# A change to a kernel

A Trainium2 kernel in Tile. Each change is traced through the code before it is run; then its result is given, and at the end why.

## The inputs

From the reference program:

~~~python
kernel_name = 'mk_xattn_ffn_d2_seqx_r4_1a9d7b'
~~~

The reference program's inputs, by name, type and shape:

~~~text
x: float32 [4, 512, 512]
ctx_1024: float32 [4, 512, 256]
L0_xattn_in_proj_w: float32 [512, 256]
L0_xattn_conv_w: float32 [512, 4]
L0_xattn_conv_b: float32 [512]
L0_xattn_x_proj_w: float32 [48, 512]
L0_xattn_dt_proj_w: float32 [512, 16]
L0_xattn_dt_proj_b: float32 [512]
L0_xattn_A_log: float32 [512, 16]
L0_xattn_D: float32 [512]
L0_ffn_gate_weight: float32 [64, 512]
L0_ffn_gate_up_proj: float32 [64, 384, 512]
L0_ffn_down_proj: float32 [64, 512, 192]
L0_ffn_similarity: float32 [64, 64]
L1_xattn_Wq: float32 [512, 2048]
L1_xattn_Wk: float32 [256, 2048]
L1_xattn_Wv: float32 [256, 2048]
L1_xattn_Wo: float32 [2048, 512]
L1_xattn_gq: float32 [128]
L1_xattn_gk: float32 [128]
L1_ffn_w1: float32 [2048, 512]
L1_ffn_w2: float32 [512, 2048]
~~~

## The kernel

This version passes the check below. Parts that the changes do not touch are left out, as marked.

~~~python
from contextlib import ExitStack
import concourse.bass as bass
import concourse.tile as tile
from concourse import mybir
from concourse._compat import with_exitstack
from concourse.masks import make_identity
F32 = mybir.dt.float32
F16 = mybir.dt.float16
BF16 = mybir.dt.bfloat16
I16 = mybir.dt.int16
I32 = mybir.dt.int32
U32 = mybir.dt.uint32
# ... lines 13 to 17 left out
P = 128
B, S, DM = 4, 512, 512
NT = B * S // P
NC = DM // P
CTX = 256
EPS = 1e-5
DS, DC, DR = 16, 4, 16
NG = 4
E, TOPK, SEL, FI = 64, 8, 4, 192
THRESH = 0.5
FL = FI - P
ROOMS = ((352, 2), (328, 4), (312, 8), (300, 12), (292, 16), (284, 24), (276, 30), (268, 36),
         (264, 40), (256, 46), (248, 54), (240, 58), (232, E))
THREE = 40
LESS = [(m - less, end) for (m, end), less in zip(ROOMS, [m for m, _ in ROOMS[1:]] + [0])]
ROOM = [next(m for m, end in ROOMS if i < end) for i in range(E)]
BASE = [2 * i + min(i, THREE) for i in range(E + 1)]
ROWS = [sum(ROOM[:i]) for i in range(E + 1)]
NB = BASE[E]
# ... lines 37 to 43 stand in the diff
class Common:
    def __init__(self, tc, pool):
        nc = tc.nc
        self.tc, self.nc, self.pool = tc, nc, pool
        self.ident = pool.tile([P, P], F32, name="ident")
        make_identity(nc, self.ident)
        self.ones = pool.tile([P, P], F32, name="ones")
        nc.vector.memset(self.ones, 1.0)
        self.half = pool.tile([P, 1], F32, name="mhalf")
        nc.vector.memset(self.half, -0.5)
    def gains(self, w):
        nc, pool = self.nc, self.pool
        g = pool.tile([HD, 2], F32, name="gains")
        nc.gpsimd.dma_start(g[:, 0:1], w["gq"])
        nc.gpsimd.dma_start(g[:, 1:2], w["gk"])
        self.gkq = pool.tile([HD, 1], F32, name="gkq")
        nc.gpsimd.tensor_tensor(self.gkq, g[:, 0:1], g[:, 1:2], ALU.mult)
        nc.gpsimd.tensor_scalar(self.gkq, self.gkq, HD ** -0.5, None, ALU.mult)
def rsqrt(nc, pool, out, v, tag):
    shape = list(out.shape)
    r = pool.tile(shape, F32, name=f"rs_r_{tag}", tag=f"rs_r_{tag}")
    t = pool.tile(shape, F32, name=f"rs_t_{tag}", tag=f"rs_t_{tag}")
    nc.scalar.activation(t, v, AF.Sqrt)
    nc.vector.reciprocal(r, t)
    nc.vector.tensor_tensor(t, r, r, ALU.mult)
    nc.vector.tensor_tensor(t, t, v, ALU.mult)
    nc.vector.tensor_scalar(t, t, -0.5, 1.5, ALU.mult, ALU.add)
    nc.vector.tensor_tensor(out, r, t, ALU.mult)
def layernorm_stats(nc, pool, xs, tag):
    n = len(xs)
    mv = pool.tile([P, n, 2], F32, name=f"mv_{tag}", tag=f"mv_{tag}")
    for i, x in enumerate(xs):
# ... lines 76 to 81 left out
    rsqrt(nc, pool, rstd, ve, tag)
    return mv, rstd
class Plan:
    def __init__(self):
        self.steps, self.count, self.now = [], 0, 0
    def at(self, time, f, *a):
        self.steps.append((time, self.count, f, a))
# ... lines 89 to 95 left out
class Stats:
    def __init__(self, cm, x_all, pool, work):
        self.cm, self.x_all, self.work = cm, x_all, work
# ... lines 99 to 101 left out
    def tile(self, t):
        nc = self.cm.nc
        st = self.work.tile([P, 6], F32, name="s_st")
        nc.vector.bn_stats(st, self.x_all[:, t, :])
        nc.vector.bn_aggr(self.mv[t // NC][:, t % NC, :], st)
# ... lines 107 to 113 left out
class Gate:
    W = E + SEL
    def __init__(self, cm, x_all, w, dr, const, work, rows, turned, psum, stats):
        self.cm, self.x_all, self.dr, self.stats = cm, x_all, dr, stats
# ... lines 118 to 121 left out
        self.four = const.tile([P, TOPK], F32, name="four")
        nc.vector.memset(self.four, 2.0)
        self.s = {}
    def norm(self, t):
        nc = self.nc
        b, i = divmod(t, NC)
        xn = self.s[t] = self.rows.tile([P, DM], F32, name="g_xn")
        nc.scalar.activation(xn, self.x_all[:, t, :], AF.Identity,
                             bias=self.stats.nmr[b][:, i:i + 1],
                             scale=self.stats.rstd[b][:, i:i + 1])
        nc.sync.dma_start(self.dr["xn"][t * P:(t + 1) * P, :], xn)
    def turn(self, t):
# ... lines 134 to 176 left out
def ssm_phase(ctx, cm, x_all, w, kv, router_stats):
    tc, nc = cm.tc, cm.nc
    pool = {n: ctx.enter_context(tc.tile_pool(name=f"a_p{n}", bufs=n)) for n in (1, 2, 3, 4, 5, 6)}
    cp = ctx.enter_context(tc.tile_pool(name="a_const", bufs=1))
    small = ctx.enter_context(tc.tile_pool(name="a_small", bufs=2))
    dp = ctx.enter_context(tc.tile_pool(name="a_dram", bufs=1, space=DRAM))
    ps = ctx.enter_context(tc.tile_pool(name="a_ps", bufs=1, space=PSUM))
    py = ctx.enter_context(tc.tile_pool(name="a_py", bufs=1, space=PSUM))
    pda = ctx.enter_context(tc.tile_pool(name="a_pda", bufs=2, space=PSUM))
    KC = CTX // P
    NP = DS // 2
# ... lines 188 to 218 left out
    for at, rows_ in ((slice(0, DR), slice(0, DR)), (slice(R // 2, R), slice(DR, DR + 2 * DS))):
# ... lines 220 to 253 left out
            nc.tensor.matmul(pin, winT[:, k, c * P:(c + 1) * P], s["ctx"][:, k, DC - 1:],
                             start=k == 0, stop=k == KC - 1)
    def take_conv_0(c):
# ... lines 257 to 262 left out
        nc.scalar.activation(u, pin, AF.Identity, bias=vecs["conv_b"][:, c:c + 1],
                             scale=vecs["conv_w"][:, c, DC - 1:])
# ... lines 265 to 275 left out
    def fold(c):
        t = wsc[c] = pool[3].tile([P, DC, CTX], F32, name="wsc", tag="dBu" if c < 3 else "hc")
        for j in range(DC):
            scale = vecs["conv_w"][:, c, j:j + 1]
# ... lines 280 to 316 left out
    def silu_gz(b):
        s = st[b]
        for c in range(NC):
            gz = pool[5].tile([P, S], F32, name="gz")
            nc.scalar.activation(gz, x_all[:, b * NC + c, :], AF.Silu, bias=s["nmr"][:, c:c + 1],
                                 scale=s["rstd"][:, c:c + 1])
# ... lines 323 to 333 left out
        for name, row in (("bb", g * NG), ("cb", DS + g * NG)):
# ... lines 335 to 374 left out
    def load_wv(n):
        g = n // (S // P) % (H // HG)
        cols = slice(g * HG * HD, (g + 1) * HG * HD)
# ... lines 378 to 382 left out
        at = slice(DC - 1 + kc * P, DC - 1 + (kc + 1) * P)
        for k in range(KC):
            nc.tensor.matmul(pv, st[b]["ctx"][:, k, at], Wv[:, k, :], start=k == 0,
                             stop=k == KC - 1)
# ... lines 387 to 400 left out
    def decays(q, early=False):
        if q < len(seq) and q not in dAs:
# ... lines 403 to 405 left out
            for j in range(2):
                n = 2 * i + j
                nc.scalar.activation(dAs[q][:, j, :], st[b]["delta"][c], AF.Exp,
                                     scale=negA[:, c, n:n + 1])
# ... lines 410 to 436 left out
    def direct(b, c):
        st[b]["Du"] = pool[1].tile([P, S], F32, name="Du")
        nc.scalar.activation(st[b]["Du"], st[b]["u"][c], AF.Copy, scale=vecs["D"][:, c:c + 1])
# ... lines 440 to 450 left out
        t = pool[1].tile([P, NC, P], F32, name="yg")
# ... lines 452 to 498 left out
    keys = Keys(cm, w, kv, cm.k_small, lambda n: pool[1].tile([P, S], F32, name=f"k_{n}",
                                                              tag={"sq": "e", "kT": "wt"}[n]),
                key_bank, lambda b: (st[b]["ctx"], DC - 1))
# ... lines 502 to 578 left out
    for q, (b, c, i) in enumerate(seq):
# ... lines 580 to 585 left out
        if i == 3:
            direct(b, c)
# ... lines 588 to 595 left out
        late = 6 if c == NC - 1 or q < NP else 1
        if i == late + 1:
# ... lines 598 to 600 left out
        if i == late:
# ... lines 602 to 633 left out
def moe_phase(ctx, cm, x_all, w, kv, dr, router_stats, out):
    tc, nc = cm.tc, cm.nc
    keep = ctx.enter_context(tc.tile_pool(name="b_keep", bufs=1))
    dp = ctx.enter_context(tc.tile_pool(name="b_dram", bufs=1, space=DRAM))
    y_dram = dp.tile([ROWS[E], DM], F32, name="y_dram")
    z_dram = dp.tile([NOV * P, DM], F32, name="z_dram")
    r = dict(wk=keep.tile([P, NT, TOPK], F32, name="wk"),
             pos=keep.tile([P, NT, TOPK], I32, name="pos"),
# ... lines 642 to 646 left out
    tern = Ternary(cm, keep, w)
    late = ctx.enter_context(tc.tile_pool(name="b_late", bufs=1))
    with ExitStack() as es:
        more = es.enter_context(tc.tile_pool(name="b_more", bufs=1))
        keys = Keys(cm, w, kv, cm.k_small, None, None, None)
        with tc.manual_schedule(), tc.tile_pool(name="e_w", bufs=4) as wp:
            ex = Experts(cm, w, dr, y_dram, r, wp)
            route(cm, x_all, w, dr, router_stats, r, more, late, keys, ex)
            ctx_k = ex.run(tern, more, late, keys, kv)
        many = nc.values_load(r["many"][0:1, 0:1], min_val=0, max_val=NOV)
# ... lines 657 to 663 stand in the diff
    for t in range(NT):
        for k in range(TOPK):
            combine_slot(cm, gp, x_all, y_dram, wk, pos, t, k)
def combine_slot(cm, pool, x_all, y_dram, wk, pos, t, k):
    nc = cm.nc
    yg = gather(nc, pool, "yg", DM, y_dram[:, :], pos[:, t, k:k + 1])
    nc.vector.scalar_tensor_tensor(x_all[:, t, :], yg, wk[:, t, k:k + 1], x_all[:, t, :],
                                   ALU.mult, ALU.add)
@with_exitstack
def route(ctx, cm, x_all, w, dr, router_stats, r, more, late, keys, ex):
    tc, nc = cm.tc, cm.nc
    cp = ctx.enter_context(tc.tile_pool(name="r_const", bufs=1))
    p2 = ctx.enter_context(tc.tile_pool(name="r_p2", bufs=2))
    p3 = ctx.enter_context(tc.tile_pool(name="r_p3", bufs=3))
    ps = ctx.enter_context(tc.tile_pool(name="r_ps", bufs=1, space=PSUM))
    pt2 = ctx.enter_context(tc.tile_pool(name="r_pt", bufs=2, space=PSUM))
    pl1 = ctx.enter_context(tc.tile_pool(name="r_pl", bufs=1, space=PSUM))
    vec, gp, act, pe = nc.vector, nc.gpsimd, nc.scalar, nc.tensor
    plan = Plan()
    LOW, SL = 11, TOPK
# ... lines 684 to 687 left out
    def iota(shape, name, pattern, mult=0, dtype=I32, long=False):
        t = late.tile(shape, dtype, name=name, tag="hq") if long else cp.tile(shape, dtype, name=name)
        gp.iota(t, pattern=pattern, base=0, channel_multiplier=mult)
        return t
    def cast(t, name, dtype=F32):
        f = c[name] = cp.tile(list(t.shape), dtype, name=name)
# ... lines 694 to 704 left out
    def made(name, shape, pattern, mult=0, dtype=F32):
# ... lines 706 to 719 left out
    router = Gate(cm, x_all, w, dr, cp, p2, p3, pt2, pl1, router_stats)
    nc.sync.dma_start(sim, w["similarity"])
    k_ctx = cp.tile([P, CTX // P, S], F32, name="k_ctx")
    nc.sync.dma_start(k_ctx, w["ctxT"][:, S:2 * S].rearrange("(k p) s -> p k s", p=P))
    keys.load(H // 2, H, late, "hid")
    keys.row = lambda n: cp.tile([P, S], F32, name=f"k_{n}")
    keys.psum = lambda shape, name: pl1.tile(shape, F32, name=name, tag="k")
    keys.ctx = lambda b: (k_ctx, 0)
    heads = list(range(H // 2, H))
    def some_key():
        keys.task(1, heads.pop(0))
    m48 = r["m48"] = more.tile([P, NT, 2, E], F16, name="m48")
    mT = late.tile([E, NT, P], F16, name="mT", tag="Th")
# ... lines 733 to 735 left out
    def count(t):
# ... lines 737 to 740 left out
        h, i = divmod(t, HALF)
# ... lines 742 to 808 left out
        at = slice(h * HALF, (h + 1) * HALF)
# ... lines 810 to 816 left out
        at = slice(h * HALF, (h + 1) * HALF)
        v = p2.tile([P, HALF, TOPK], I32, name="v")
        vec.tensor_scalar(v, top[:, at, :], -1.0, None, ALU.add)
        for out, op, by in ((col, ALU.arith_shift_right, 7), (lin, ALU.bitwise_and, P - 1)):
# ... lines 821 to 834 left out
        act.activation(ot, ol, AF.Copy, scale=c["tok"][:, t:t + 1])
        c["ot", t], c["ob", t] = ot, ob
    def tokens(t):
        if t == 0:
            c["list"] = pt2.tile([P, 3 * E], F32, name="plist", tag="pt")
# ... lines 840 to 854 left out
        ks = cp.tile([E, E], F32, name="keys")
# ... lines 856 to 859 left out
        c["at"] = cp.tile([E, E], F16, name="at")
        vec.tensor_scalar(c["at"], c["e"][0:E, :], place, None, ALU.is_equal)
# ... lines 862 to 867 left out
    def to_places():
# ... lines 869 to 875 left out
        pk = ps.tile([P, 3, E], F32, name="ptok", tag="big1")
# ... lines 877 to 899 left out
    for t in range(2):
        ahead("norm", t)
        ahead("turn", t)
# ... lines 903 to 905 left out
    for t in range(0, NT, 2):
        ahead("turn", t + 2)
# ... lines 908 to 912 left out
        ahead("turn", t + 3)
# ... lines 914 to 965 left out
    plan.run()
    assert not heads
class Keys:
    KC = CTX // P
    KB = S // P
    def __init__(self, cm, w, kv, small, row, psum, ctx, direct=None):
        self.cm, self.nc, self.w, self.kv = cm, cm.nc, w, kv
        self.small, self.row, self.psum, self.ctx, self.direct = small, row, psum, ctx, direct
# ... lines 974 to 980 stand in the diff
                                   self.w["Wk"][:, cols].rearrange("(k p) e -> p k e", p=P))
        for h in range(h0, h1):
            self.wk[h] = t[:, :, (h - h0) * HD:(h - h0 + 1) * HD]
    def task(self, b, h):
        ctx, at = self.ctx(b)
        pk = self.psum([HD, S], "pk")
        for k in range(self.KC):
            self.nc.tensor.matmul(pk, self.wk[h][:, k, :], ctx[:, k, at:at + S], start=k == 0,
                                  stop=k == self.KC - 1)
        self.pk = b, h, pk
    def evict(self, vec=None):
# ... lines 992 to 1004 stand in the diff
            return
        i, sq = self.sq
        pss = self.psum([P, self.KB], "kpss")
        for j in range(self.KB):
            self.nc.tensor.matmul(pss[:, j:j + 1], sq[:, j * P:(j + 1) * P], self.cm.ones[:, 0:1],
                                  start=True, stop=True)
        self.sq, self.pss = None, (i, pss)
    def take(self):
        if self.pss is None:
            return
        i, pss = self.pss
# ... lines 1016 to 1022 stand in the diff
        self.pss = None
def gather(nc, pool, name, width, table, index):
    n = index.shape[0]
    t = pool.tile([P, width], F32, name=name)
    nc.gpsimd.indirect_dma_start(out=t[0:n, :], out_offset=None, in_=table,
                                 in_offset=bass.IndirectOffsetOnAxis(ap=index, axis=0))
    return t
class Expert:
    def __init__(self, cm, wp, sp, yp, ps, pg, po, w, xn_dram):
        self.cm, self.nc = cm, cm.nc
        self.wp, self.sp, self.yp, self.ps, self.pg, self.po = wp, sp, yp, ps, pg, po
        self.w, self.xn_dram = w, xn_dram
    def load(self, widx, toks):
        s = {}
        self.load_rows(s, toks)
        self.load_weights(s, widx)
        return s
    def load_rows(self, s, toks):
        s["n"] = [t.shape[0] for t in toks]
        s["xg"] = [gather(self.nc, self.wp, f"xg{min(j, 1)}", DM, self.xn_dram[:, :], t)
                   for j, t in enumerate(toks)]
# ... lines 1044 to 1049 left out
    def turn_x(self, s, j):
# ... lines 1051 to 1082 left out
    def down(self, s, outs):
        nc, n, h, wd, W = self.nc, s["n"], s["h"], s["wd"], DM // 2
        rows = [slice(j * P, j * P + m) for j, m in enumerate(n)]
        halves = slice(0, FL), slice(FL, P)
        narrow = len(n) == 3 and n[2] <= P // 2
        wide = n[:2] if narrow else n
        pos = [self.po.tile([P, DM], F32, name="po") for _ in n]
        for j, m in enumerate(wide):
            nc.tensor.matmul(pos[j][0:m, :], h[:, 0, rows[j]], wd[:, 0, :], start=True, stop=False)
        if narrow:
            parts = [(pos[2][i * FL:i * FL + n[2], 0:W], slice(i * W, (i + 1) * W))
                     for i in range(2)]
            for out, at in parts:
                nc.tensor.matmul(out, h[:, 0, rows[2]], wd[:, 0, at], start=True, stop=False)
            for (out, at), half in zip(parts, halves):
                nc.tensor.matmul(out, h[half, 1, rows[2]], wd[half, 1, at], start=False, stop=True)
        for j, m in enumerate(wide):
            half = halves[j % 2]
            nc.tensor.matmul(pos[j][0:m, :], h[half, 1, rows[j]], wd[half, 1, :], start=False,
                             stop=True)
        for j, (m, out) in enumerate(zip(n, outs)):
            yo = self.yp.tile([P, DM], F32, name="yo")
            if narrow and j == 2:
                for (po, at), half, copy in zip(parts, halves,
# ... lines 1107 to 1110 left out
            else:
                (nc.scalar.copy if j == 1 else nc.vector.tensor_copy)(yo[0:m, :], pos[j][0:m, :])
                nc.sync.dma_start(out, yo[0:m, :])
class Experts:
    def __init__(self, cm, w, dr, y_dram, r, wp):
        self.cm, self.w, self.dr, self.y_dram, self.r, self.wp = cm, w, dr, y_dram, r, wp
# ... lines 1117 to 1126 left out
    def run(self, tern, more, late, keys, kv):
        with ExitStack() as es:
            return self.run_in(es, tern, more, late, keys, kv)
    def run_in(self, ctx, tern, more, late, keys, kv):
        cm, ex, st = self.cm, self.ex, self.st
        tc = cm.tc
        ex.sp = ctx.enter_context(tc.tile_pool(name="e_s", bufs=2))
        ex.yp = ctx.enter_context(tc.tile_pool(name="e_y", bufs=3))
        ex.ps = ctx.enter_context(tc.tile_pool(name="e_ps", bufs=2, space=PSUM))
        ex.pg = ctx.enter_context(tc.tile_pool(name="e_pg", bufs=3, space=PSUM))
        ex.po = ctx.enter_context(tc.tile_pool(name="e_po", bufs=3, space=PSUM))
        tp = ctx.enter_context(tc.tile_pool(name="e_t", bufs=2))
        kp = ctx.enter_context(tc.tile_pool(name="e_k", bufs=1))
        key_list, ctx_k = key_tasks(keys, self.w, kp, late, ex.ps)
        slots, norms = slot_tasks(cm, self.dr, kv, self.r, more, ex.ps)
        tasks = slots + tern.tasks(tp, ex.ps) + norms
# ... lines 1143 to 1147 left out
        for i in range(E + 2):
# ... lines 1149 to 1151 left out
            for m in range(3):
                if 1 <= i <= E:
                    ex.gate_up(st[i - 1], m)
                if i < E:
                    ex.turn_x(st[i], m)
            if i >= 2 and key_list:
                key_list.pop(0)()
            if i >= 2:
                ends = list(range(ROWS[i - 2], ROWS[i - 1], P)) + [ROWS[i - 1]]
                ex.down(st[i - 2], [self.y_dram[r0:r1, :] for r0, r1 in zip(ends, ends[1:])])
                while tasks and done < (i - 1) * many / QUOTA:
                    tasks.pop(0)()
                    done += 1
            keys.squares()
        assert not tasks and not key_list
# ... lines 1167 to 1195 stand in the diff
    vec, gp, act, pe = nc.vector, nc.gpsimd, nc.scalar, nc.tensor
    c = {}
    codes, chosen = r["codes"], r["chosen"]
    wt = r["weights"] = pool.tile([P, NT, E], F32, name="wt")
    tmp = pool.tile([P, NT, E], F32, name="slot_tmp")
    LOW = 11
    top = pool.tile([P, NT, TOPK], F32, name="slot_top")
    def rooms():
        place, room, nov = r["place"], r["room"], r["nov"]
        t = pool.tile([E, 1], F32, name="s_t")
        for n, (less, end) in enumerate(LESS):
            out = room if n == 0 else t
            vec.tensor_scalar(out, place, float(end), float(less), ALU.is_lt, ALU.mult)
# ... lines 1209 to 1214 left out
        first = c["first"] = pool.tile([E, 1], F32, name="s_first")
        for n, (less, end) in enumerate(LESS):
            out = first if n == 0 else t
            vec.tensor_scalar(out, place, float(end), float(less), ALU.min, ALU.mult)
            if n > 0:
                vec.tensor_tensor(first, first, t, ALU.add)
# ... lines 1221 to 1226 left out
        vec.tensor_tensor(first, first, e, ALU.subtract)
# ... lines 1228 to 1231 left out
    def row(name):
        d = pool.tile([E, E], F32, name="s_diag")
        vec.tensor_scalar(d, cm.ident[0:E, 0:E], c[name], None, ALU.mult)
        pp = ps.tile([P, E], F32, name="prow", tag="pt")
        pe.matmul(pp, cm.ones[0:E, :], d, start=True, stop=True)
        c[name] = pool.tile([P, E], F32, name=f"s_{name}_row")
        vec.tensor_copy(c[name], pp)
    def load():
        nc.sync.dma_start(wt, dr["z"][:, :, 0, 0:E].rearrange("t p e -> p t e"))
# ... lines 1241 to 1249 left out
    def remap(q):
        at = slice(q * NC, (q + 1) * NC)
# ... lines 1252 to 1260 left out
    def inside(n):
# ... lines 1262 to 1265 left out
        elif n == 2:
            vec.tensor_tensor(codes, codes, bmid(c["first"], NT), ALU.add)
# ... lines 1268 to 1279 left out
            vec.tensor_reduce(r["wk"][:, :, k:k + 1], tmp, AX.X, ALU.add)
# ... lines 1281 to 1283 left out
        vec.tensor_tensor(r["wk"], r["wk"], f, ALU.mult)
        vec.tensor_scalar(f, top, -1.0, 0.0, ALU.add, ALU.max)
        vec.tensor_copy(r["pos"], f)
    KB = S // P
    late = {b * H + h for b, h in KEYS_LATE}
    cols = []
# ... lines 1290 to 1295 left out
    def key_norms(step):
        if step == 0:
            c["rk"] = pool.tile([P, n], F32, name="krk")
# ... lines 1299 to 1324 left out
def rest(ctx, cm, x_all, w, xn_dram, z_dram, r, many):
    tc, nc = cm.tc, cm.nc
    vec, gp = nc.vector, nc.gpsimd
    cp = ctx.enter_context(tc.tile_pool(name="o_const", bufs=1))
    p2 = ctx.enter_context(tc.tile_pool(name="o_p2", bufs=2))
    shape = [P, NT, TOPK]
    def iota(shape, name, pattern, mult=0, dtype=F32):
# ... lines 1332 to 1344 left out
    with tc.tile_pool(name="o_ps", bufs=1, space=PSUM) as ps:
# ... lines 1346 to 1373 left out
        ef, inner, over, wo, row = (cp.tile(shape, F32, name=f"o_{n}")
# ... lines 1375 to 1396 left out
        pos = cp.tile(shape, I32, name="o_pos")
# ... lines 1398 to 1400 left out
        parts = []
        for name, op, by in (("blk", ALU.arith_shift_right, 7), ("lin", ALU.bitwise_and, P - 1)):
# ... lines 1403 to 1408 left out
        for t in range(NT):
            for k in range(TOPK):
                ob = p2.tile([P, NOV], F16, name="o_ob")
                vec.tensor_scalar(ob, iota_b16, parts[0][:, t, k:k + 1], None, ALU.is_equal)
                ol = p2.tile([P, P], F16, name="o_ol")
                vec.tensor_scalar(ol, iota_p16, parts[1][:, t, k:k + 1], tokf[:, t:t + 1],
                                  ALU.is_equal, ALU.mult)
                nc.tensor.matmul(ptok, ol, ob, start=t == 0 and k == 0,
                                 stop=t == NT - 1 and k == TOPK - 1)
# ... lines 1418 to 1431 left out
    ps = ctx.enter_context(tc.tile_pool(name="o_eps", bufs=1, space=PSUM))
    pg = ctx.enter_context(tc.tile_pool(name="o_pg", bufs=3, space=PSUM))
    ex = Expert(cm, wp, wp, wp, ps, pg, ps, w, xn_dram)
    with tc.For_i(0, many, 1) as i:
        at = wp.tile([P, 2], I32, name="o_at")
        vec.tensor_copy(at[:, 0:1], tok[:, bass.ds(i, 1)])
        vec.tensor_copy(at[:, 1:2], widx[:, bass.ds(i, 1)])
        s = ex.load(at[:, 1:2], [at[:, 0:1]])
        ex.turn_x(s, 0)
# ... lines 1441 to 1443 left out
    combine(cm, x_all, z_dram, wo, pos)
class Ternary:
    def __init__(self, cm, keep, w):
        self.cm, self.w = cm, w
# ... lines 1448 to 1452 left out
    def tasks(self, pool, ps):
        cm, nc = self.cm, self.cm.nc
        L = NC * DH // (2 * NC)
        def load(n, c):
            t = pool.tile([P, L], F32, name="wf")
            if n == 0:
                nc.sync.dma_start(t, self.w["w1T"][c // 2 * P:(c // 2 + 1) * P,
                                                   c % 2 * L:(c % 2 + 1) * L])
            else:
                k = L // DM
                src = self.w["w2T"].rearrange("(k p) o -> p k o", p=P)
                nc.sync.dma_start(t.rearrange("p (k o) -> p k o", k=k),
                                  src[:, c * k:(c + 1) * k, :])
            return t
        loads = [(n, c) for n in range(2) for _ in range(2) for c in range(2 * NC)]
        ready = []
        def fetch():
            if loads:
                ready.append(load(*loads.pop(0)))
        def add(n, c):
            nc.vector.tensor_reduce(self.part[n][:, c:c + 1], ready.pop(0), AX.X, ALU.add,
                                    apply_absolute_value=True)
            fetch()
# ... lines 1476 to 1482 left out
        def round_(n, c):
# ... lines 1484 to 1486 left out
            nc.scalar.activation(self.out[n][:, c * L:(c + 1) * L], t, AF.Copy, bias=-MAGIC)
            fetch()
        nc.vector.tensor_copy(self.identb, cm.ident)
        calls = [(fetch,), (fetch,)]
        for n in range(2):
            calls += [(add, n, c) for c in range(2 * NC)] + [(mean, n)]
            calls += [(round_, n, c) for c in range(2 * NC)]
        return [lambda f=f, a=a: f(*a) for f, *a in calls]
def quantize(nc, out, t, scale):
# ... lines 1496 to 1502 stand in the diff
    pmm = ctx.enter_context(tc.tile_pool(name="c_pmm", bufs=3, space=PSUM))
    psc = ctx.enter_context(tc.tile_pool(name="c_psc", bufs=2, space=PSUM))
    ptr = ctx.enter_context(tc.tile_pool(name="c_ptr", bufs=2, space=PSUM))
    pav = ctx.enter_context(tc.tile_pool(name="c_pav", bufs=1, space=PSUM))
    W4 = HG * HD
    KB = S // P
    NG4 = H // HG
    half = pool[1].tile([P, HG], F32, name="half")
    nc.vector.memset(half, -0.5)
    groups = [(b, g) for b in range(B) for g in range(NG4)]
    heads = [(b, g, h) for b, g in groups for h in range(HG)]
    xnTs, st = {}, {}
    ks, vs, eTs, oTs, es = {}, {}, {}, {}, {}
    rows = [(t, k) for t in range(NT) for k in range(TOPK)]
    ygs = []
    def fetch(n, into=None):
        for _ in range(n):
            t, k = rows.pop(0)
            yg = pool[4].tile([P, DM], F32, name="yg") if into is None else into
            nc.gpsimd.indirect_dma_start(
                out=yg, out_offset=None, in_=y_dram[:, :],
                in_offset=bass.IndirectOffsetOnAxis(ap=pos[:, t, k:k + 1], axis=0))
            ygs.append((yg, t, k))
    def add(n):
        for _ in range(n):
            yg, t, k = ygs.pop(0)
            nc.vector.scalar_tensor_tensor(x_all[:, t, :], yg, wk[:, t, k:k + 1], x_all[:, t, :],
                                           ALU.mult, ALU.add)
    def stats(t, name):
        sts = small.tile([P, 6], F32, name=f"st_{name}")
        nc.vector.bn_stats(sts, x_all[:, t, :])
        mv = small.tile([P, 2], F32, name=f"mv_{name}")
        nc.vector.bn_aggr(mv, sts)
        ve = small.tile([P, 1], F32, name=f"ve_{name}")
        nc.gpsimd.tensor_scalar(ve, mv[:, 1:2], EPS, None, ALU.add)
        rstd = small.tile([P, 1], F32, name=f"rstd_{name}")
        nc.gpsimd.tensor_tensor(rstd, ve, half[:, 0:1], ALU.pow)
        st[name, t] = mv, rstd
    def normed(t, name):
        mv, rstd = st.pop((name, t))
        xn = st[name, t] = pool[1].tile([P, DM], F32, name=f"xn_{name}")
        nc.vector.tensor_scalar(xn, x_all[:, t, :], mv[:, 0:1], rstd, ALU.subtract, ALU.mult)
        return xn
    def turn_x(t):
# ... lines 1547 to 1552 left out
    def load_q(j):
# ... lines 1554 to 1559 left out
    def load_o(b, g):
        s = st[b, g]
        s["Wo"] = pool[2].tile([P, HG, DM], F32, name="Wo")
        nc.sync.dma_start(s["Wo"], w["Wo"][g * W4:(g + 1) * W4, :].rearrange("(h p) e -> p h e",
                                                                             p=P))
    def load_kv(n):
        if n < len(heads):
            b, g, h = heads[n]
            kT = pool[3].tile([HD, S], F32, name="kT")
            nc.sync.dma_start(kT, kv["k"][b, g * HG + h])
            rk = pool[2].tile([HD, S], F32, name="rk")
            first = (b * H + g * HG + h) * KB
            r = kv["r"][first:first + KB, :].rearrange("n p -> (n p)")
            nc.sync.dma_start(rk, r.unsqueeze(0).to_broadcast([HD, S]))
# ... lines 1574 to 1583 stand in the diff
        pq = pmm.tile([P, HG, HD], F32, name="pq", tag="pmm")
        for c in range(NC):
            nc.tensor.matmul(pq.rearrange("p h d -> p (h d)"), xnTs[b * NC + i][:, c, :],
                             s["Wq"][:, c, :], start=c == 0, stop=c == NC - 1)
        sq = pool[1].tile([P, HG, HD], F32, name="sq")
        nc.scalar.activation(sq, pq, AF.Square)
        s["q"] = pq, sq
    def norm_q(b, g):
        pq, sq = st[b, g]["q"]
        ms = small.tile([P, HG], F32, name="qms")
        nc.vector.tensor_reduce(ms, sq, AX.X, ALU.add)
        rq = small.tile([P, HG], F32, name="rq")
        nc.gpsimd.tensor_scalar(ms, ms, 1.0 / HD, EPS, ALU.mult, ALU.add)
        nc.gpsimd.tensor_tensor(rq, ms, half, ALU.pow)
        st[b, g]["q"] = pq, rq
    def scale_q(b, g):
        pq, rq = st[b, g]["q"]
        qn = st[b, g]["q"] = pool[1].tile([P, HG, HD], F32, name="qn")
        nc.vector.tensor_tensor(qn, pq, rq.unsqueeze(2).to_broadcast([P, HG, HD]), ALU.mult)
    def turn_q(b, g, i):
        s = st[b, g]
        if i == 0:
            s["qT"] = pool[2].tile([HD, HG, S], F32, name="qT")
        qn = s.pop("q")
        pt = ptr.tile([P, HG, P], F32, name="pqt", tag="pt")
        for h in range(HG):
            nc.tensor.transpose(pt[:, h, :], qn[:, h, :], cm.ident)
        nc.scalar.copy(s["qT"][:, :, i * P:(i + 1) * P], pt)
    def scores(n, i):
        b, g, h = heads[n]
        pscore = psc.tile([P, S], F32, name="psc")
        nc.tensor.matmul(pscore, st[b, g]["qT"][:, h, i * P:(i + 1) * P], ks[n],
                         start=True, stop=True)
        mx = small.tile([P, 1], F32, name="mx")
        nc.vector.tensor_reduce(mx, pscore, AX.X, ALU.max, negate=True)
        e = pool[3].tile([P, S], F32, name="e")
        tot = small.tile([P, 1], F32, name="tot")
        nc.scalar.activation(e, pscore, AF.Exp, bias=mx, accum_out=tot)
        es[n, i] = e, tot
    def weights(n, i):
# ... lines 1624 to 1626 left out
    def turn(n, i):
        if i == 0:
            eTs[n] = pool[1].tile([P, KB, S], F32, name="eT")
        e, _ = es.pop((n, i))
        pt = ptr.tile([P, KB, P], F32, name="pet", tag="pt")
        for kc in range(KB):
            nc.tensor.transpose(pt[:, kc, :], e[:, kc * P:(kc + 1) * P], cm.ident)
        nc.scalar.copy(eTs[n][:, :, i * P:(i + 1) * P], pt)
    def values(n):
        po = pav.tile([HD, S], F32, name="po")
        eT, v = eTs.pop(n), vs.pop(n)
        for kc in range(KB):
            nc.tensor.matmul(po, v[:, kc, :], eT[:, kc, :], start=kc == 0, stop=kc == KB - 1)
        oTs[n] = pool[7].tile([HD, S], F32, name="oT")
        nc.scalar.copy(oTs[n], po)
    def project(j, i, pool=pmm, tag="pmm"):
        b, g = groups[j]
        px = pool.tile([P, DM], F32, name="px", tag=tag)
        for h in range(HG):
            nc.tensor.matmul(px, oTs[j * HG + h][:, i * P:(i + 1) * P], st[b, g]["Wo"][:, h, :],
                             start=h == 0, stop=h == HG - 1)
        st["px", i] = px
    def take_projected(j, i):
        xv = x_all[:, groups[j][0] * NC + i, :]
# ... lines 1651 to 1653 left out
    w1 = tern.out[0].rearrange("p (c o) -> p c o", c=NC)
    w2 = tern.out[1].rearrange("p (k o) -> p k o", k=NH)
    ff = {}
    def scales(mx, wm, name):
        nc.vector.tensor_scalar(mx, mx, EPS, None, ALU.max)
        sc = small.tile([P, 1], F32, name=f"sc{name}")
        nc.vector.reciprocal(sc, mx)
        nc.vector.tensor_scalar(sc, sc, 127.0, None, ALU.mult)
        de = small.tile([P, 1], F32, name=f"de{name}")
# ... lines 1663 to 1674 left out
    def ffn_xq(t):
        sc, de = ff.pop(t)
        xq = pool[1].tile([P, DM], BF16, name="xq")
        quantize(nc, xq, st.pop(("d", t)), sc)
        ff[t] = de, xq
    def ffn_xT(t):
        de, xq = ff.pop(t)
        xT = pool[1].tile([P, NC, P], BF16, name="Tx")
        turn_b(xT, xq, NC, "x")
        ff[t] = de, xT
    def ffn_up(t, half):
        if half == 0:
            de, xT = ff.pop(t)
            turn = t >= NT - NC and t % 2
            hid = (pool[1] if turn else late).tile([P, DH], F32, name="hid",
# ... lines 1690 to 1693 left out
        hid = ff[t][0]
# ... lines 1695 to 1700 left out
    def ffn_max(t, n):
        hid, hmx = ff[t]
        nc.vector.tensor_reduce(hmx[:, n:n + 1], hid[:, n * CH:(n + 1) * CH], AX.X, ALU.max,
                                apply_absolute_value=True)
    def ffn_h(t):
        hid, hmx = ff.pop(t)
        mx = small.tile([P, 1], F32, name="mxb")
        nc.vector.tensor_reduce(mx, hmx, AX.X, ALU.max)
        turn = t >= NT - NC and t % 2
        hq = (pool[2] if turn else late).tile([P, DH], BF16, name="hq", tag="qT" if turn else "hq")
        ff[t] = hid, hq, *scales(mx, tern.mean[1], "b")
    def ffn_hq(t, n):
        hid, hq, sc, de = ff[t]
        at = slice(n * CH, (n + 1) * CH)
        quantize(nc, hq[:, at], hid[:, at], sc)
    def ffn_hT(t, n):
        hid, hq, sc, de = ff[t]
        if n == 0:
            ff["hT"] = late.tile([P, NH, P], BF16, name="Th")
        turn_b(ff["hT"][:, n * 8:(n + 1) * 8, :], hq[:, n * 8 * P:(n + 1) * 8 * P], 8, "h")
# ... lines 1721 to 1726 left out
    def ffn_y(t):
        *_, de = ff.pop(t)
        po = ff.pop(("po", t))
        y = ff[t] = pool[1].tile([P, DM], F32, name="y", tag="sq" if t >= NT - NC else "xn_d")
        nc.vector.scalar_tensor_tensor(y, po, de, x_all[:, t, :], ALU.mult, ALU.add)
    def store(t):
        nc.sync.dma_start(out[t * P:(t + 1) * P, :], ff.pop(t))
    front, back = {}, {}
    def put(where, u, f, *a):
        where.setdefault(u, []).append((f, *a))
    last = len(groups) - 1
    for n, (b, g, h) in enumerate(heads):
        j = n // HG
        u = n * KB
        if j < last and j > 0:
            after = groups[j + 1]
            put(front, u + 1, queries, *after, h)
            put(back, u + 2, norm_q, *after)
            put(back, u + 3, scale_q, *after)
            put(front, u + 4, turn_q, *after, h)
        if j > 0:
            put(front, u + 4, project, j - 1, h)
            put(back, u + 5, take_projected, j - 1, h)
        if h == 0:
            put(back, u, load_q, j + 2)
            put(back, u + 1, load_o, b, g)
        put(back, u + 3, load_kv, n + 3)
        put(back, u + 3, norm_k, n + 2)
        at = n % H
        if b + 1 < B:
            for k in range(3):
                if 0 <= 3 * (at - 2) + k < NC * TOPK:
                    put(back, u + k, add, 1)
            if 0 <= 3 * (at - 1) < NC * TOPK:
                put(back, u + 2, fetch, min(3, NC * TOPK - 3 * (at - 1)))
            if at >= 11 and at < 15:
                t = (b + 1) * NC + at - 11
                put(back, u + 1, stats, t, "c")
                put(back, u + 3, normed, t, "c")
                put(front, u + 4, turn_x, t)
        if b > 0 and h == 1:
            t = (b - 1) * NC + g
            put(back, u + 2, stats, t, "d")
            put(back, u + 4, ffn_x, t)
            put(back, u + 5, ffn_xq, t)
            put(front, u + 6, ffn_xT, t)
            put(front, u + 7, ffn_up, t, 0)
            put(front, u + 11, ffn_up, t, 1)
            for k, at in enumerate((8, 9, 12, 12)):
                put(back, u + at, ffn_max, t, k)
            put(back, u + 12, ffn_h, t)
            for k in range(4):
                put(back, u + 13 + k // 2, ffn_hq, t, k)
            put(front, u + 14, ffn_hT, t, 0)
            put(front, u + 15, ffn_hT, t, 1)
            put(front, u + 15, ffn_down, t, 0)
            put(front, u + 19, ffn_down, t, 1)
            put(back, u + 20, ffn_y, t)
            put(back, u + 21, store, t)
    def do(where, u):
        for f, *a in where.pop(u, []):
# ... lines 1788 to 1843 stand in the diff
        nc.scalar.copy(rows, pr)
        for b in (2, 3):
            at = (b * H + first) * KB
# ... lines 1847 to 1853 stand in the diff
        f(*a)
    load_q(2)
# ... lines 1856 to 1868 stand in the diff
            scores(n, i)
        if i == 2:
            values(n - 1)
        turn(*divmod(u - 2, KB))
        do(front, u)
        if n < len(heads):
            weights(*divmod(u - 1, KB))
        do(back, u)
        if u == len(heads) * KB:
            weights(*divmod(u - 1, KB))
    values(len(heads) - 1)
    for u in range(u + 1, u + 10):
        do(front, u)
        do(back, u)
    assert not front
    t0 = (B - 1) * NC
    def first(i):
# ... lines 1886 to 1889 left out
    for i in range(2):
        first(i)
# ... lines 1892 to 1894 left out
    for i in range(NC + 1):
# ... lines 1896 to 1920 left out
        if i + 2 < NC:
            first(i + 2)
@with_exitstack
def whole(ctx, tc, io):
    nc = tc.nc
    keep = ctx.enter_context(tc.tile_pool(name="keep", bufs=1))
    x_all = keep.tile([P, NT, DM], F32, name="x_all")
    cm = Common(tc, keep)
    dp = ctx.enter_context(tc.tile_pool(name="kv", bufs=1, space=DRAM))
    kv = dict(v=dp.tile([B, H // HG, P, S // P, HG * HD], F32, name="v_dram"),
              k=dp.tile([B, H, HD, S], F32, name="k_dram"),
              ms=dp.tile([P, B * H * (S // P)], F32, name="ms_dram"),
              r=dp.tile([B * H * (S // P), P], F32, name="r_dram"))
    dr = dict(xn=dp.tile([B * S, DM], F32, name="xn_dram"),
              z=dp.tile([NT, P, 3, Gate.W], F32, name="z_dram"))
    cm.k_small = ctx.enter_context(tc.tile_pool(name="k_small", bufs=2))
    stats = Stats(cm, x_all, keep, cm.k_small)
    with tc.manual_schedule():
        ssm_phase(cm, x_all, io, kv, stats)
    moe_phase(cm, x_all, io, kv, dr, stats, io["out"])
def kernel(**inputs):
# ... lines 1942 to 1949 left out
    cols = np.r_[0:FI, FI + P:2 * FI, FI:FI + P]
# ... lines 1951 to 1987 left out
~~~

## The check

Each version is built for the chip and then run in the instruction-level simulator with its race detector on. The run must end, and the outputs must be finite and agree with the reference within bounds. A version can fail by a data race, a semaphore race, a deadlock, NaN or inf, wrong values, a read of memory that it has not written, or a refusal by the build. The simulator fills memory that was never written with NaN and refuses most reads of bytes that still belong to an earlier tile. Tile gives a tile its slot at its first write; tiles of one tag take their slots in the order in which the code first writes them, while other ready work may be reordered; a deadlock over slots is found when the kernel is built.

## Change 1, to the kernel above

~~~diff
--- before.py
+++ after.py
@@ -37,7 +37,7 @@
 NOV = (B * S * TOPK - (ROOM[-1] - P + 1)) // P
 H, HD = 16, 128
 HG = 4
-KEYS_LATE = [(b, h) for b in (2, 3) for h in range(8, H)]
+KEYS_LATE = [(b, h) for b in (2, 3) for h in range(6, H)]
 DH = 2048
 RESET = 1e30
 MAGIC = 12582912.0
@@ -657,7 +657,7 @@
         with tc.If(many > 0):
             rest(cm, x_all, w, dr["xn"], z_dram, r, many)
     with tc.manual_schedule():
-        attend(cm, x_all, w, kv, y_dram, r["wk"], r["pos"], tern, late, ctx_k, keys.wk, out)
+        attend(cm, x_all, w, kv, y_dram, r["wk"], r["pos"], tern, late, ctx_k, keys, out)
 @with_exitstack
 def combine(ctx, cm, x_all, y_dram, wk, pos):
     gp = ctx.enter_context(cm.tc.tile_pool(name="b_comb", bufs=8))
@@ -974,7 +974,7 @@
         self.wk = {}
         self.pk = self.sq = self.pss = None
     def load(self, h0, h1, pool, tag):
-        t = pool.tile([P, self.KC, (h1 - h0) * HD], F32, name="k_w", tag=tag)
+        t = self.w_tile = pool.tile([P, self.KC, (h1 - h0) * HD], F32, name="k_w", tag=tag)
         for h in range(h0, h1, HG):
             cols = slice(h * HD, min(h + HG, h1) * HD)
             self.nc.sync.dma_start(t[:, :, cols.start - h0 * HD:cols.stop - h0 * HD],
@@ -992,13 +992,17 @@
         if self.pk is None:
             return
         b, h, pk = self.pk
-        sq, kT = self.row("sq"), self.row("kT")
+        sq, parts = self.row("sq"), self.row("kT")
+        if not isinstance(parts, list):
+            parts = [parts]
         self.nc.scalar.activation(sq, pk, AF.Square)
-        if vec is None:
-            self.nc.scalar.activation(kT, pk, AF.Copy, scale=self.cm.gkq)
-        else:
-            vec.tensor_scalar(kT, pk, self.cm.gkq, None, ALU.mult)
-        self.nc.sync.dma_start(self.kv["k"][b, h], kT)
+        for n, kT in enumerate(parts):
+            cols = slice(n * S // len(parts), (n + 1) * S // len(parts))
+            if vec is None:
+                self.nc.scalar.activation(kT, pk[:, cols], AF.Copy, scale=self.cm.gkq)
+            else:
+                vec.tensor_scalar(kT, pk[:, cols], self.cm.gkq, None, ALU.mult)
+            self.nc.sync.dma_start(self.kv["k"][b, h, :, cols], kT)
         self.pk, self.sq = None, (b * H + h, sq)
     def squares(self):
         if self.sq is None:
@@ -1016,7 +1020,7 @@
         if self.direct is None:
             ms = self.small.tile([P, self.KB], F32, name="k_ms")
         else:
-            ms, self.direct = self.direct[:, 0:self.KB], self.direct[:, self.KB:]
+            ms = self.direct(*divmod(i, H))
         self.nc.scalar.activation(ms, pss, AF.Copy, bias=EPS, scale=1.0 / HD)
         if self.direct is None:
             self.nc.sync.dma_start(self.kv["ms"][:, i * self.KB:(i + 1) * self.KB], ms)
@@ -1167,29 +1171,23 @@
         return ctx_k
 def key_tasks(keys, w, pool, late, ps):
     nc = keys.nc
-    left = [(b, h) for b in (2, 3) for h in (6, 7)] + [(1, h) for h in range(3, H // 2)]
-    late_b = KEYS_LATE[0][0]
+    left = [(1, h) for h in range(3, H // 2)]
     ctx = {}
     keys.row = lambda n: pool.tile([P, S], F32, name=f"k_{n}")
     keys.psum = lambda shape, name: ps.tile(shape, F32, name=name, tag="pt")
     keys.ctx = lambda b: (ctx[b], 0)
-    def load(b0, h0, b, h):
-        if b != b0:
-            t = ctx[b] = late.tile([P, CTX // P, S], F32, name="k_ctx",
-                                   tag="hq" if b > late_b else "Th")
-            nc.sync.dma_start(t, w["ctxT"][:, b * S:(b + 1) * S].rearrange("(k p) s -> p k s",
-                                                                           p=P))
-        if h // (2 * HG) != h0 // (2 * HG):
-            h0 = h // (2 * HG) * 2 * HG
-            keys.load(h0, h0 + 2 * HG, late, "hid")
+    def load(b, tag):
+        ctx[b] = late.tile([P, CTX // P, S], F32, name="k_ctx", tag=tag)
+        nc.sync.dma_start(ctx[b], w["ctxT"][:, b * S:(b + 1) * S].rearrange("(k p) s -> p k s", p=P))
     def task(n):
         keys.task(*left[n])
         keys.evict()
-        if n + 1 < len(left):
-            load(*left[n], *left[n + 1])
-        else:
-            load(*left[n], late_b, KEYS_LATE[0][1])
-    load(-1, -1, *left[0])
+        if n + 1 == len(left):
+            load(2, "Th")
+            keys.load(H // 2, H, late, "hid")
+    load(1, "Th")
+    keys.load(0, H // 2, late, "hid")
+    load(3, "hq")
     return [lambda n=n: task(n) for n in range(len(left))], ctx
 def slot_tasks(cm, dr, kv, r, pool, ps):
     nc = cm.nc
@@ -1496,7 +1494,7 @@
     nc.vector.tensor_scalar(t, t, scale, MAGIC, ALU.mult, ALU.add)
     nc.gpsimd.tensor_scalar(out, t, -MAGIC, 1.0, ALU.add, ALU.mult)
 @with_exitstack
-def attend(ctx, cm, x_all, w, kv, y_dram, wk, pos, tern, late, ctx_k, wk_k, out):
+def attend(ctx, cm, x_all, w, kv, y_dram, wk, pos, tern, late, ctx_k, made, out):
     tc, nc = cm.tc, cm.nc
     pool = {n: ctx.enter_context(tc.tile_pool(name=f"c_p{n}", bufs=n)) for n in (1, 2, 3, 4, 7)}
     small = ctx.enter_context(tc.tile_pool(name="c_small", bufs=3))
@@ -1574,10 +1572,10 @@
             vs[n] = pool[4].tile([P, KB, HD], F32, name="v")
             nc.sync.dma_start(vs[n], kv["v"][b, g, :, :, h * HD:(h + 1) * HD])
             ks[n] = kT, rk
-    def norm_k(n):
+    def norm_k(n, engine=nc.gpsimd):
         if n < len(heads):
             kT, rk = ks[n]
-            nc.gpsimd.tensor_tensor(kT, kT, rk, ALU.mult)
+            engine.tensor_tensor(kT, kT, rk, ALU.mult)
             ks[n] = kT
     def queries(b, g, i):
         s = st[b, g]
@@ -1788,56 +1786,67 @@
             f(*a)
     n_ms = len(KEYS_LATE) * KB
     ms = pool[1].tile([P, n_ms], F32, name="k_ms")
+    first = KEYS_LATE[0][1]
     inside = [False]
+    def column(b, h):
+        n = ((b - 2) * (H - first) + h - first) * KB
+        return ms[:, n:n + KB]
     def key_row(n):
         if not inside[0]:
             return pool[7].tile([P, S], F32, name=f"k_{n}", tag="oT")
-        return (late.tile([P, S], F32, name="k_kT", tag="Th") if n == "kT" else
-                pool[1].tile([P, S], F32, name="k_sq", tag="xn_d"))
+        return ([pool[1].tile([P, S // 2], F32, name=f"k_kT{tag}", tag=tag) for tag in ("xq", "Tx")]
+                if n == "kT" else pool[1].tile([P, S], F32, name="k_sq", tag="xn_d"))
     def key_bank(shape, name):
         if name == "kpss":
             return pav.tile(shape, F32, name=name, tag="po")
         return (pmm.tile(shape, F32, name=name, tag="pmm") if inside[0] else
                 psc.tile(shape, F32, name=name, tag="psc"))
     keys = Keys(cm, w, kv, small, key_row, key_bank,
-                lambda b: (ctx_k[b], 0), direct=ms)
-    keys.wk = wk_k
-    first = KEYS_LATE[0][1]
+                lambda b: (ctx_k[b], 0), direct=column)
+    keys.wk = made.wk
+    order = [(b, h) for h in list(range(8, H)) + [6, 7] for b in (2, 3)]
+    def load_last():
+        t = made.w_tile[:, :, 0:2 * HD]
+        nc.sync.dma_start(t, w["Wk"][:, first * HD:(first + 2) * HD].rearrange("(k p) e -> p k e",
+                                                                               p=P))
+        for n in range(2):
+            keys.wk[first + n] = t[:, :, n * HD:(n + 1) * HD]
     load_q(0)
-    load_kv(0)
     steps = []
     def later(time, f, *a):
         steps.append((time, len(steps), f, a))
-    GAP, FLIGHT = 1.25, 3.5
+    GAP, FLIGHT, TILE = 1.25, 5, 12
     wide = pool[1].tile([P, KB, S], F32, name="yg_first", tag="eT")
-    for n in range(NC * TOPK):
-        later(n * GAP, fetch, 1, wide[:, n - KB] if KB <= n < 2 * KB else None)
-        later(n * GAP + FLIGHT, add, 1)
     for i in range(NC):
-        end = (i + 1) * TOPK * GAP + FLIGHT
+        for k in range(TOPK):
+            later(i * TILE + k * GAP, fetch, 1, wide[:, k - KB] if k >= KB and i < 2 else None)
+            later(i * TILE + k * GAP + FLIGHT, add, 1)
+        end = i * TILE + TOPK * GAP + FLIGHT - 0.5
         later(end, stats, i, "c")
-        later(end + 2.5, normed, i, "c")
-        later(end + 3, turn_x, i)
-        for g, t in ((0, end + 4), (1, end + 9)):
+        later(end + 2, normed, i, "c")
+        later(end + 2.6, turn_x, i)
+        for g, t in ((0, end + 3.5), (1, end + 8.5)):
             later(t, queries, 0, g, i)
-            later(t + 5.5, norm_q, 0, g)
-            later(t + 8, scale_q, 0, g)
-            later(t + 8.5, turn_q, 0, g, i)
-        later(end + 14, scores, 0, i)
+            later(t + 5, norm_q, 0, g)
+            later(t + 7.3, scale_q, 0, g)
+            later(t + 7.8, turn_q, 0, g, i)
+        later(end + 13, scores, 0, i)
         if i < KB - 1:
-            later(end + 18, weights, 0, i)
+            later(end + 17, weights, 0, i)
         if i < KB - 2:
-            later(end + 19, turn, 0, i)
-    for f, n, time in ((load_q, 1, 6), (load_kv, 1, 12), (load_kv, 2, 18),
-                       (norm_k, 0, 20.5), (norm_k, 1, 30.5), (norm_k, 2, 40.5)):
+            later(end + 18, turn, 0, i)
+    for f, n, time in ((load_kv, 0, 8.1), (load_q, 1, 13.3), (load_kv, 1, 17), (load_kv, 2, 25)):
         later(time, f, n)
+    later(24, load_last)
+    for n in range(3):
+        later(20.5 + 12 * n, norm_k, n, nc.vector)
     def some_keys(b, h):
         keys.task(b, h)
         keys.squares()
         keys.evict()
         keys.take()
     def last_keys():
-        rsqrt(nc, small, ms, ms, "late")
+        rsqrt(nc, pool[1], ms, ms, "late")
         pr = ptr.tile([n_ms, P], F32, name="pkr", tag="pt")
         nc.tensor.transpose(pr, ms, cm.ident)
         rows = pool[1].tile([n_ms, P], F32, name="k_rows", tag="xn_d")
@@ -1847,7 +1856,7 @@
             nc.sync.dma_start(kv["r"][at:at + n_ms // 2, :],
                               rows[(b - 2) * n_ms // 2:(b - 1) * n_ms // 2, :])
     for i in range(H // 2):
-        later(2.6 * i if i < 7 else 22, some_keys, *KEYS_LATE[i])
+        later(2.6 * i if i < 7 else 22, some_keys, *order[i])
     later(26, keys.squares)
     later(26.5, keys.take)
     for *_, f, a in sorted(steps, key=lambda x: x[:2]):
@@ -1856,13 +1865,14 @@
     load_o(0, 0)
     load_kv(3)
     inside[0] = True
-    for i in range(H // 2):
+    rest = order[H // 2:]
+    for i, (b, h) in enumerate(rest):
         u = KB * (i + 1) + 3
-        put(front, u, keys.task, *KEYS_LATE[H // 2 + i])
+        put(front, u, keys.task, b, h)
         put(back, u, keys.evict)
         put(front, u + 1, keys.squares)
         put(back, u + 1, keys.take)
-    put(back, KB * (H // 2 + 1) + 4, last_keys)
+    put(back, KB * (len(rest) + 1) + 4, last_keys)
     for u in range(KB, len(heads) * KB + 2):
         n, i = divmod(u, KB)
         if n < len(heads):
~~~

### Trace

1. The hunks in order.
- `KEYS_LATE`: h from 6, so 20 pairs instead of 16.
- `attend` receives the `keys` object as `made`; `Keys.load` records `self.w_tile`.
- `evict`: `kT` may be a list of column parts, each with its own copy and DMA into `kv["k"][b, h, :, cols]`.
- `take`: `ms = self.direct(b, h)`.
- `key_tasks`: only batch 1, heads 3..7; contexts under tags "Th" (batches 1, 2) and "hq" (batch 3); weights under "hid".
- `norm_k` takes an engine.
- `attend`: `column`, `key_row` on tags "xq" and "Tx", `order`, `load_last` into `w_tile`, new times, `wide` used for i < 2, `rsqrt` scratch in `pool[1]`, `rest` with 12 tasks.

2. `column`. n_ms = 20·4 = 80, H − first = 10. (2,6) gives 0:4, (2,15) 36:40, (3,6) 40:44, (3,15) 76:80. In `last_keys`, `at = (b*H + 6)*4` is 152 and 216, each with 40 rows, so 152:192 and 216:256 of 256. `rows[0:40]` and `rows[40:80]` match. `pr` has 80 partitions, which is legal. All 80 columns are written if all 20 tasks reach `take`.

3. Do all 20 reach `take`? `order[0:8]` is (2,8),(3,8),…,(2,11),(3,11), at times 0, 2.6, …, 15.6, 22. Each `some_keys` squares the previous task. The squares at 26 and take at 26.5 finish the eighth. `rest` is heads 12..15 for i = 0..7, then (2,6),(3,6),(2,7),(3,7) at u = 39, 43, 47, 51. The last take is `back` 52, and `last_keys` is `back` 4·13+4 = 56. All 80 columns precede `rsqrt`.

4. `load_last` at time 24 writes `made.w_tile[:, :, 0:256]`. The last `keys.load` on that object is `load(H // 2, H, late, "hid")` in `task(4)`, so these columns hold heads 8 and 9. Their readers are order[0..3] at times 0 to 7.8, all traced before 24. Tile orders the DMA after those matmuls on the same tile. Heads 10..15 sit at columns 256 and up, untouched. `keys.wk[6]` and `wk[7]` are replaced before u = 39, so the stale entries in the earlier "hid" tile are never read in `attend`. The source columns 768:1024 are heads 6 and 7.

5. Tag "hid" in `late` (`bufs=1`). `w_tile` is now last read at u = 51. The first FFN has b = 1, h = 1, so n = 17, u = 68, and `ffn_up` is at u = 75, after the release.

6. Tags "Th" and "hq". `ctx[2]` ("Th") is last read at u = 47 and `ctx[3]` ("hq") at u = 51. `ffn_h` is at 80 and `ffn_hT` at 82, both later. Inside the loop `kT` no longer uses "Th", which `ctx[2]` now holds. The new tags "xq" and "Tx" take [128, 256] fp32, 1 KiB each. That equals `xq` [128, 512] bf16 and `Tx` [128, 4, 128] bf16, so neither slot grows. The evicts end at 51, and `ffn_xq` at 73 is later. Each part is released by its sync DMA.

7. `load(3, "hq")` moves to the start of `key_tasks`, on the sync queue. Who holds "hq" then? `iota(..., long=True)` in `route` allocates `late.tile(..., tag="hq")`. Could a reader come later, in `slot_tasks` or the expert loop? If so, this DMA would wait for it ahead of the expert stores. The uses of `long=True` lie in left-out lines. The printed `r` entries that survive `route` come from `keep` or `more`, and `c` is local to `route`. `load(1, "Th")` stood at the same point before, against `mT`. Nothing printed shows a late reader.

8. The end of `key_tasks`: `task(4)` runs `keys.task(1,7)` first, then loads `ctx[2]` into "Th" and heads 8..15 into "hid". Both wait only for matmuls already traced. `key_list` has 5 entries, popped at i = 2..6, so the assert holds.

9. Readers of the late keys. `load_kv(n+3)` for (2,6) has n+3 = 38, at `back` 35·4+3 = 143, far after `last_keys` at 56. `key_norms` in the expert phase excludes `late = {b*H+h for KEYS_LATE}`, which now also covers heads 6 and 7. The `cols` construction is left out, but it is derived from that set.

10. Gathers. Tile i fetches at 12i + 1.25k and adds 5 later. `pool[4]` "yg" for i = 0: k = 0..3 at 0 to 3.75, freed at 5 to 8.75. k = 4..7 use `wide[:, 0..3]`. For i = 1, fetches at 12 onward find the yg slots free. `wide` is rewritten from 17, after its adds at 10 to 13.75, and its last add is at 25.75. For i = 2, all eight use yg: the fetch k = 4 at 29.0 ties with the add k = 0 at 24+5 = 29.0. The sort key includes `len(steps)`, and the add of k = 0 was appended first, so it is traced first. 1.25k is exact in floating point, so the ties at 30.25, 31.5 and 32.75 resolve the same way. At most 4 tiles are live. The FIFO `ygs` keeps pairs aligned.

11. Tag "eT" (`bufs=1`): `turn(0,0)` is at end+18 with end₀ = 14.5, so 32.5. That is after `wide`'s last add at 25.75.

12. Single-slot state `s["q"]` and `sq`/`qn`, with end = 14.5, 26.5, 38.5, 50.5. For g = 0, i = 0: queries 18, norm 23, scale 25.3, turn 25.8. For g = 1: queries 23, norm 28, scale 30.3, turn 30.8. At time 23, `norm_q(0,0)` was appended before `queries(0,1)`, so `sq` is read before it is reallocated. At 30, `queries(0,0,1)` takes `sq` after the norm at 28. At 35 the same tie order holds. `qn` is written at 25.3, turned at 25.8, and rewritten at 30.3. "pmm" holds at most two `pq` of three. `load_q(1)` at 13.3 precedes 23. `stats` at 14.5 follows the last add at 13.75.

13. Keys of the first heads. `load_kv` 0, 1, 2 run at 8.1, 17, 25 and `norm_k` at 20.5, 32.5, 44.5. `rk` has two slots: the third load at 25 follows `norm_k(0)` at 20.5. `scores(0,0)` at 27.5 follows the norm. `load_kv(3)` needs a `kT` slot of three; kT0 is freed by `scores(0,3)` at 63.5, traced earlier. The vector `tensor_tensor` has both SBUF inputs at partition 0. "psc" (2 slots): the `pk` at 22 is evicted within the same call. "e" (3 slots): e0 is turned at 32.5 and e1 at 44.5, before `scores(0,3)`.

14. Space. `ms` grows by 64 B. The two scratch tiles take 320 B each in `pool[1]` and leave `small`, which held three copies of each at 256 B. The net change is small or negative.

15. Weighing. No printed line yields a fault. The riskiest new access is the `load_last` DMA over live weight columns. It is closed by `order`, which puts heads 8 and 9 before time 24 and heads 6 and 7 at u ≥ 39. The residual risk is a slot wait on "hq" in unprinted lines. The version should pass.

Verdict before the run: it passes the check (chance of passing: 77 in 100).

### Result

The version passed the check. It also gave the right result on a Trainium2 chip.

## Why change 1 passed

A near version deadlocked:

~~~text
DeadlockException: Deadlock detected!
Tile k_kT_13079 (needed by I-13081, InstActivation from kernel.py::998) is waiting for a slot of tag 'Th' of pool 'b_late' (bufs=1); all of that tag's slots are held by k_ctx_6092.
Tile psc_13121 (needed by I-13122, InstMatmult from kernel.py::1609) is waiting for a slot of tag 'psc' (without tag= or offset=, a tile's tag is its name) of pool 'c_psc' (bufs=2); all of that tag's slots are held by psc_13083, psc_13105.
[cut]
~~~

From that version to this one:

~~~diff
--- before.py
+++ after.py
@@ -993,11 +993,15 @@
             return
         b, h, pk = self.pk
-        sq, kT = self.row("sq"), self.row("kT")
+        sq, parts = self.row("sq"), self.row("kT")
+        if not isinstance(parts, list):
+            parts = [parts]
         self.nc.scalar.activation(sq, pk, AF.Square)
-        if vec is None:
-            self.nc.scalar.activation(kT, pk, AF.Copy, scale=self.cm.gkq)
-        else:
-            vec.tensor_scalar(kT, pk, self.cm.gkq, None, ALU.mult)
-        self.nc.sync.dma_start(self.kv["k"][b, h], kT)
+        for n, kT in enumerate(parts):
+            cols = slice(n * S // len(parts), (n + 1) * S // len(parts))
+            if vec is None:
+                self.nc.scalar.activation(kT, pk[:, cols], AF.Copy, scale=self.cm.gkq)
+            else:
+                vec.tensor_scalar(kT, pk[:, cols], self.cm.gkq, None, ALU.mult)
+            self.nc.sync.dma_start(self.kv["k"][b, h, :, cols], kT)
         self.pk, self.sq = None, (b * H + h, sq)
     def squares(self):
@@ -1791,6 +1795,6 @@
         if not inside[0]:
             return pool[7].tile([P, S], F32, name=f"k_{n}", tag="oT")
-        return (late.tile([P, S], F32, name="k_kT", tag="Th") if n == "kT" else
-                pool[1].tile([P, S], F32, name="k_sq", tag="xn_d"))
+        return ([pool[1].tile([P, S // 2], F32, name=f"k_kT{tag}", tag=tag) for tag in ("xq", "Tx")]
+                if n == "kT" else pool[1].tile([P, S], F32, name="k_sq", tag="xn_d"))
     def key_bank(shape, name):
         if name == "kpss":
~~~

The tightest place is tag "Th" in `late`, which has one slot. The last task of `key_tasks` runs `load(2, "Th")`. The new `order` interleaves batches 2 and 3, so `ctx[2]` is read until task (2,7) at u = 47. Before the change, all eight batch-2 tasks ran before `inside[0] = True`, so "Th" was free for `k_kT`.

The near version kept `late.tile([P, S], F32, name="k_kT", tag="Th")`. The first evict inside the loop, at u = 7, needed that slot. The message names the pair: `k_kT_13079`, needed by I-13081, waits on `k_ctx_6092`, the batch-2 context, since it is the last `k_ctx` that the code loads under "Th". The scores' `Exp` calls likely queue behind that copy, since `attend` runs inside `tc.manual_schedule()`, where each engine issues its instructions in the order in which the kernel wrote them. Then `psc_13083` and `psc_13105` stay held, I-13122 waits, and TensorE does not reach the remaining batch-2 matmuls. That deadlock yields no program.

The rule comes from the message: a tile of a `bufs=1` tag cannot be written while another tile holds the slot, here until the holder's last read. The line `for tag in ("xq", "Tx")` keeps it right. Two [128, 256] fp32 halves, 1 KiB each, take slots that the FFN first needs at u = 73 and 74, after the last evict at 51. The loop over `parts` in `evict` writes them.

The trace in hindsight. Step 6 decided it: `ctx[2]` holds "Th" until u = 47, and `kT` has left that tag. Step 15 named `load_last` as riskiest; the near version's deadlock points to "Th".

Step 7 is false in "`load(1, "Th")` stood at the same point before". The earlier first load was `load(-1, -1, *left[0])` with `left[0]` = (2,6), so batch 2's context went into "Th" there.

Steps 5, 7 and 9 rested on left-out lines: the tag of `hid` in `ffn_up`, the uses of `long=True`, and `cols`. The successful build settles the slot doubt on "hq", and the correct values settle `key_norms`.

To carry over. When a reordering extends the last read of a tile in a `bufs=1` tag, list every later tile of that tag and check that its first write is traced after that last read, or that this read does not wait behind that write.
